# A change to a kernel

A Trainium2 kernel in raw Bass. Each change is traced through the code before it is run; then its result is given, and at the end why.

## The inputs

From the reference program:

~~~python
kernel_name = 'mk_adj_ffn_d1_adj_r2_8a59fe'
~~~

The reference program's inputs, by name, type and shape:

~~~text
x: float32 [8, 2048, 128]
adj: float32 [2048, 2048]
L0_gnn_W: float32 [128, 128]
L0_ffn_router_w: float32 [8, 128]
L0_ffn_w1: float32 [8, 128, 128]
L0_ffn_b1: float32 [8, 128]
L0_ffn_w2: float32 [8, 128, 128]
L0_ffn_b2: float32 [8, 128]
~~~

## The kernel

This version passes the check below. Parts that the changes do not touch are left out, as marked.

~~~python
import concourse.bass as bass
from concourse import mybir
from contextlib import ExitStack
FP32 = mybir.dt.float32
FP32R = mybir.dt.float32r
ALU = mybir.AluOpType
ACT = mybir.ActivationFunctionType
AX = mybir.AxisListType
P = 128
class Plan:
    pass
def wait(eng, semaphore, n):
    if not isinstance(n, int) or n > 0:
        eng.wait_ge(semaphore, n)
def block(m, k):
    return 16 * k + m if k < 8 else 16 * m + k - 120
def gnn_moe_kernel(nc, x, adj, gnn_w, router_w, w1, b1, w2, b2, out):
    B, N, D = x.shape
    E = router_w.shape[0]
    MB = N // P
    CW = 512
    Q = CW // P
    U = 2 * MB
    v = Plan()
    v.x, v.adj, v.gnn_w, v.router_w, v.w1, v.b1, v.w2, v.b2, v.out = x, adj, gnn_w, router_w, w1, b1, w2, b2, out
    v.B, v.N, v.D, v.E, v.MB, v.CW, v.Q, v.U = B, N, D, E, MB, CW, Q, U
# ... lines 27 to 35 left out
    with ctx:
        limit = nc.sbuf_usable_end
        cursor = [nc.sbuf_base]
        def sb(name, shape, dt, at=None):
            c = cursor if at is None else at
            size = 4
            for n in shape[1:]:
                size *= n
            c[0] = (c[0] + 63) // 64 * 64
            t = nc.alloc_sbuf_tensor_at(name, shape, dt, offset=c[0])
            c[0] += size
            return t
        def sem(name):
            return ctx.enter_context(nc.semaphore(name))
        v.banks = [ctx.enter_context(nc.psum_tensor(f"bank{i}", [P, 512], FP32)) for i in range(8)]
# ... lines 51 to 66 left out
        y0_at = cursor[0]
# ... lines 68 to 79 left out
        for i, start in enumerate((y0_at, misc, stage_at[1])):
            at = [start]
            v.low[i] = sb(f"low{i}", [P, N], FP32, at)
            v.up[i] = sb(f"up{i}", [P, MB - 1, P], FP32, at)
            ends[i] = at[0]
        assert ends[0] <= y0_at + (MB // 2) * CW * 4 and ends[2] <= stage_at[1] + 2 * N * 4
        setup_at = [ends[1]]
        v.col_sum = sb("col_sum", [P, MB, P], FP32, setup_at)
        v.deg_low = sb("deg_low", [P, MB, Q], FP32, setup_at)
        v.deg_row = sb("deg_row", [P, MB], FP32, setup_at)
        v.deg_raw = sb("deg_raw", [P, MB], FP32, setup_at)
        v.deg_none = sb("deg_none", [P, MB], FP32, setup_at)
        v.deg_safe = sb("deg_safe", [P, MB], FP32, setup_at)
        at = [setup_at[0]]
# ... lines 94 to 99 stand in the diff
        v.x_var = sb("x_var", [P, U, Q], FP32, at)
        v.x_rstd = sb("x_rstd", [P, U, Q], FP32, at)
        v.y_scale = sb("y_scale", [P, MB, Q], FP32, at)
        assert at[0] <= limit, at
        late = at[0]
        at = [misc]
        v.x_res = sb("x_res", [P, Q, P], FP32, at)
        v.x1 = sb("x1", [P, Q, P], FP32, at)
        v.z = sb("z", [P, Q, P], FP32, at)
        v.res = sb("res", [P, Q, P], FP32, at)
        v.router = sb("router", [P, 5, P], FP32R, at)
        v.z_hl = sb("z_hl", [P, 2, CW], FP32R, at)
        v.stats = sb("stats", [P, Q, 6], FP32, at)
# ... lines 113 to 140 left out
        at = [y0_at]
# ... lines 142 to 162 left out
        assert at[0] <= y0_at, at
        setup, graph, experts = setup_stage(nc, sem, v), graph_stage(nc, sem, v), expert_stage(nc, sem, v)
        with nc.Block() as block_:
# ... lines 166 to 176 left out
            def _(pe):
                setup.tensor(pe)
                graph.tensor(pe)
                experts.tensor(pe)
            @block_.scalar
            def _(act):
                setup.scalar(act)
                graph.scalar(act)
                experts.scalar(act)
            @block_.vector
            def _(dve):
                setup.vector(dve)
                graph.vector(dve)
# ... lines 190 to 198 stand in the diff
    x_var_done = sem("x_var_done")
    x_rstd_done = sem("x_rstd_done")
    y_scale_done = sem("y_scale_done")
    pr.xt_turned = xt_turned = sem("xt_turned")
    pr.xt_copied = xt_copied = sem("xt_copied")
    hw_done = sem("hw_done")
    pr.hw_kept = hw_kept = sem("hw_kept")
    hw_scaled = sem("hw_scaled")
    KEPT_RAW = pr.KEPT_RAW = 4
    y1_made = sem("y1_made")
    y1_hi_done = sem("y1_hi_done")
# ... lines 210 to 222 stand in the diff
    def average_w(pe):
        pe.matmul(ps_p[1][:, 0:P], v.mean_of[:, :], v.gnn_w_sb[:, :], start=True, stop=True).then_inc(w_mean_done, 1)
    def centre_w(dve):
        dve.wait_ge(w_mean_done, 1)
        dve.tensor_tensor(out=v.gnn_w_sb[:, :], in0=v.gnn_w_sb[:, :], in1=ps_p[1][:, 0:P],
                          op=ALU.subtract).then_inc(w_centred, 1)
    def statistics(dve, k):
        raw = v.x_raw[slot(k)]
        dve.wait_ge(x_in[slot(k)], loads_until(k))
        for q in range(Q):
            dve.bn_stats(out=v.x_stats[:, q, :], in_=raw[:, q, :])
        dve.drain()
        for q in range(Q):
            last = dve.bn_aggr(out=v.x_mv[:, q, 0:2], in_=v.x_stats[:, q, :])
        last.then_inc(x_mv_done, 1)
        dve.wait_ge(x_mv_done, k + 1)
        dve.tensor_reduce(out=v.x_var[:, k, :], in_=v.x_mv[:, :, 1:3], axis=AX.X, op=ALU.add).then_inc(x_var_done, 1)
    def invert(pool, ks):
        a, b = ks[0], ks[-1] + 1
        pool.wait_ge(x_var_done, b)
        pool.tensor_tensor(out=v.x_rstd[:, a:b, :].rearrange("p k q -> p (k q)"),
                           in0=v.x_var[:, a:b, :].rearrange("p k q -> p (k q)"), in1=v.neg_half[:, 0:Q * (b - a)],
                           op=ALU.pow).then_inc(x_rstd_done, b - a)
    def scale_kept(pool, k):
        _, m = place(k)
        pool.wait_ge(x_rstd_done, k + 1)
        pool.wait_ge(hw_kept, k + 1)
# ... lines 250 to 252 left out
    def wait_scaled(eng, k):
        eng.wait_ge(hw_scaled, min(k + 1, KEPT_RAW))
        if k >= KEPT_RAW:
            eng.wait_ge(hw_kept, k + 1)
# ... lines 257 to 259 left out
        pool.tensor_scalar(v.y_scale[:, m, :], v.x_rstd[:, k, :], v.d_inv[:, m:m + 1], None,
                           ALU.mult).then_inc(y_scale_done, 1)
    def turn_x(pe, k):
        pe.wait_ge(x_in[slot(k)], loads_until(k))
        wait(pe, xt_copied, k)
        for q in range(Q):
            last = pe.transpose(ps_x[:, q * P:(q + 1) * P], v.x_raw[slot(k)][:, q, :], v.ident[:, :])
        last.then_inc(xt_turned, 1)
    def copy_x(act, k):
        act.wait_ge(xt_turned, k + 1)
        wait(act, hw_done, k - 1)
        act.activation(v.x_t[k % 2][:, :], ps_x[:, :], ACT.Copy).then_inc(xt_copied, 1)
    def project(pe, k):
# ... lines 273 to 282 stand in the diff
            last = pe.matmul(ps_p[k][:, q * P:(q + 1) * P], v.x_t[k % 2][:, q * P:(q + 1) * P], v.gnn_w_sb[:, :],
                             start=True, stop=True)
        last.then_inc(hw_done, 1)
    def keep(act, k):
        _, m = place(k)
        act.wait_ge(hw_done, k + 1)
        if k < KEPT_RAW:
            act.activation(v.hw0[:, m, :], ps_p[k][:, :], ACT.Copy).then_inc(hw_kept, 1)
        else:
            act.wait_ge(x_rstd_done, k + 1)
            for q in range(Q):
                last = act.activation(v.hw0[:, m, q * P:(q + 1) * P], ps_p[k][:, q * P:(q + 1) * P], ACT.Identity,
                                      scale=v.x_rstd[:, k, q:q + 1])
            last.then_inc(hw_kept, 1)
    def scale(dve, k):
# ... lines 298 to 304 left out
        dve.tensor_tensor(out=v.y1_whole[m][:, :].rearrange("p (q f) -> p q f", f=P),
                          in0=ps_p[k][:, :].rearrange("p (q f) -> p q f", f=P),
# ... lines 307 to 316 left out
    pr.load, pr.average_w, pr.centre_w, pr.statistics, pr.invert = load, average_w, centre_w, statistics, invert
    pr.scale_kept, pr.scale_by_d, pr.turn_x, pr.copy_x, pr.project = scale_kept, scale_by_d, turn_x, copy_x, project
    pr.keep, pr.scale, pr.high, pr.low, pr.wait_scaled = keep, scale, high, low, wait_scaled
    return pr
def stage_program(nc, sem, v):
    MB, Q = v.MB, v.Q
    ps_t = [v.banks[2], v.banks[3]]
    st = Plan()
    diag_done = sem("diag_done")
    st.s_turned = s_turned = sem("s_turned")
    st.hi_made = hi_made = sem("hi_made")
    st.lo_made = lo_made = sem("lo_made")
    st.acc_done = sem("acc_done")
    st.stage_out = [sem(f"stage_out{i}") for i in range(2)]
    def column(u):
        return MB - 1 - u
    def n_groups(u):
        return (column(u) + Q - 1) // Q
    def blocks(u, g):
        i = n_groups(u) - 1 - g
# ... lines 337 to 343 stand in the diff
            return FIRST.index((u, g)) + 1
        return st.ops_before[u] + (1 if g is None else 2 + g)
    def turn_index(u, g):
        return turned_first.index((u, g)) if u < 2 else st.groups_before[u] + g
    part_turned = turned_first + [(u, g) for u in range(2, MB) for g in range(n_groups(u))]
    st.ops_until = [max(ops_with(u, g) for g in [None] + list(range(n_groups(u)))) for u in range(MB)]
    def ops_for(u, m):
        return ops_with(u, None if m >= column(u) else n_groups(u) - 1 - m // Q)
    st.ops_for = ops_for
    def direct(u):
        n = column(u)
        if n < 8:
            return v.s_tri[:, 17 * n:16 * n + 16, :]
        return v.s_tri[:, 17 * n - 120:16 * 15 + n - 120 + 1:16, :]
    def diagonal(dve, u):
        n = column(u)
        dve.wait_ge(v.deg_step, v.deg_steps_until(n))
        b = block(n, n)
        dve.scalar_tensor_tensor(out=v.s_tri[:, b, :], in0=v.ident[:, :], scalar=v.deg_neg[:, n:n + 1],
                                 in1=v.s_tri[:, b, :], op0=ALU.mult, op1=ALU.add).then_inc(diag_done, 1)
    def high_direct(act, u):
        n = column(u)
        act.wait_ge(diag_done, u + 1)
        if u == 1:
            act.wait_ge(v.summed, v.all_groups)
        wait(act, st.acc_done, u - 1)
        wait(act, st.stage_out[u % 2], 16 * (u // 2))
        act.activation(v.stage[u % 2][:, 0, n:MB, :], direct(u), ACT.Copy).then_inc(hi_made, 1)
    def low_direct(dve, u):
        n = column(u)
        dve.wait_ge(hi_made, ops_with(u, None))
        dve.tensor_tensor(out=v.stage[u % 2][:, 1, n:MB, :], in0=direct(u),
                          in1=v.stage[u % 2][:, 0, n:MB, :].bitcast(FP32), op=ALU.subtract).then_inc(lo_made, 1)
    def turn_group(pe, u, g):
        n, G = column(u), turn_index(u, g)
        a, b = blocks(u, g)
        if G >= 2:
            pe.wait_ge(lo_made, ops_with(*part_turned[G - 2]))
        for m in range(a, b):
            i = m - a
            last = pe.transpose(ps_t[G % 2][:, i * P:(i + 1) * P], v.s_tri[:, block(n, m), :], v.ident[:, :])
        last.then_inc(s_turned, 1)
    def high_group(act, u, g):
        G = turn_index(u, g)
        a, b = blocks(u, g)
        act.wait_ge(s_turned, G + 1)
        act.activation(v.stage[u % 2][:, 0, a:b, :].rearrange("p m f -> p (m f)"), ps_t[G % 2][:, 0:(b - a) * P],
                       ACT.Copy).then_inc(hi_made, 1)
    def low_group(dve, u, g):
        G = turn_index(u, g)
        a, b = blocks(u, g)
        dve.wait_ge(hi_made, ops_with(u, g))
        dve.tensor_tensor(out=v.stage[u % 2][:, 1, a:b, :].rearrange("p m f -> p (m f)"),
                          in0=ps_t[G % 2][:, 0:(b - a) * P],
                          in1=v.stage[u % 2][:, 0, a:b, :].rearrange("p m f -> p (m f)").bitcast(FP32),
                          op=ALU.subtract).then_inc(lo_made, 1)
    st.n_groups, st.diagonal, st.high_direct, st.low_direct = n_groups, diagonal, high_direct, low_direct
    st.turn_group, st.high_group, st.low_group = turn_group, high_group, low_group
    return st
def setup_stage(nc, sem, v):
    E, MB, CW, Q, N = v.E, v.MB, v.CW, v.Q, v.N
# ... lines 405 to 409 left out
    summed = v.summed = sem("summed")
    relued = v.relued = sem("relued")
    col_added = sem("col_added")
    col_done = sem("col_done")
    zeroed = sem("zeroed")
    deg_step = v.deg_step = sem("deg_step")
    d_ready = v.d_ready = sem("d_ready")
    d_out_made = v.d_out_made = sem("d_out_made")
    y_hi_done = sem("y_hi_done")
    y_lo_done = v.y_lo_done = sem("y_lo_done")
    small_in = v.small_in = sem("small_in")
    v.small_loads = 3
    ROWS = list(range(MB - 1, -1, -1))
    SET = [r % 3 if r < 8 else 3 + (r - 8) % 6 for r in range(MB)]
    HALVES = [(2, 0), (2, 1), (0, 0), (0, 1), (1, 0), (1, 1)]
    FREED_BY = [None, None, None, 0, 1, 2, 3, 4, 5, 5, 6, 6, 7, 7, 8, 9]
    low = low + [v.low[i][:, h * N // 2:(h + 1) * N // 2] for i, h in HALVES]
# ... lines 427 to 446 stand in the diff
        return [a <= n < b for a, b in PARTS].index(True)
    v.deg_steps_until = lambda n: STEPS * part_of(n) + STEPS
    pr = v.pr = project_program(nc, sem, v)
    st = v.st = stage_program(nc, sem, v)
    def jobs(r):
        return range(job_first[r], job_first[r + 1]) if 0 <= r < MB else range(0)
    def row_part(j, a, b):
        if a < 8:
            return s_tri[:, 16 * a + j:16 * (b - 1) + j + 1:16, :]
        return s_tri[:, 16 * j + a - 120:16 * j + b - 120, :]
    def sync(sp):
        for r, j in enumerate(ROWS):
            s = SET[r]
            for k in jobs(r):
                pr.load(sp, k)
            if r >= 3:
                sp.wait_ge(summed, first_group[FREED_BY[r] + 1])
            sp.dma_start(low[s][:, 0:(j + 1) * P], v.adj[j * P:(j + 1) * P, 0:(j + 1) * P]).then_inc(low_in[s], 16)
# ... lines 465 to 470 stand in the diff
        pool.memset(v.mean_of[:, :], 1.0 / P).then_inc(consts_made, 1)
        pool.memset(v.neg_half[:, :], -0.5).then_inc(consts_made, 1)
        pool.memset(v.col_sum[:, MB - 1, :], 0.0).then_inc(consts_made, 1)
        for e in range(E):
            pool.memset(v.rev_iota[:, :, e:e + 1], float(E - e)).then_inc(consts_made, 1)
        pool.wait_ge(consts_made, 5 + E)
        pool.affine_select(out=ident[:, :], in_=ident[:, :], compare_op=ALU.not_equal, fill=1.0,
                           base=0, pattern=[[-1, P]], channel_multiplier=1).then_inc(consts_made, 1)
        def add_columns(j):
            pool.wait_ge(relued, until_row(j))
            wait(pool, col_added, 14 - j)
            for a, b in ((0, min(j, 8)), (8, j)):
                if b > a:
                    into = v.col_sum[:, a:b, :]
                    held = row_part(MB - 1, a, b) if j == MB - 2 else into
                    last = pool.tensor_tensor(out=into, in0=held, in1=row_part(j, a, b), op=ALU.add)
            last.then_inc(col_added, 1)
        def root(p):
            a, b = PARTS[p]
            pool.wait_ge(deg_step, STEPS * p + 4)
            pool.tensor_tensor(out=v.d_inv[:, a:b], in0=v.deg_safe[:, a:b], in1=v.neg_half[:, a:b],
                               op=ALU.pow).then_inc(d_ready, 1)
        for r, j in enumerate(ROWS):
            if r < 4:
                pr.invert(pool, jobs(r))
            for k in jobs(r - 1):
                if k < pr.KEPT_RAW:
                    pr.scale_kept(pool, k)
            if r >= 4 and jobs(r):
# ... lines 500 to 508 stand in the diff
            act.dma_start(v.rwt_sb[:, :], v.router_w.rearrange("e d -> d e")).then_inc(small_in, 16)
            act.dma_start(v.b1_sb[:, :], v.b1.rearrange("e h -> h e")).then_inc(small_in, 16)
        def relu(r, j, g):
            n = first_group[r] + g
            act.wait_ge(summed, n + 1)
            row = row_part(j, Q * g, min(Q * g + Q, j + 1))
            act.activation(row, row, ACT.Relu, accum_out=v.deg_low[:, j, g:g + 1]).then_inc(relued, 1)
        def y_high(m):
            act.wait_ge(d_ready, part_of(m) + 1)
            pr.wait_scaled(act, MB - 1 - m)
            if m < 8:
                act.wait_ge(summed, first_group[12])
# ... lines 521 to 551 stand in the diff
            n = first_group[r] + g
            s = SET[r]
            if g == 0:
                same = [i for i in range(r + 1) if SET[i] == s]
                pe.wait_ge(low_in[s], 16 * len(same))
                if j:
                    pe.wait_ge(up_in[s], 16 * len([i for i in same if ROWS[i]]))
            if n >= 36:
                pe.wait_ge(summed, n - 1)
            elif n >= 3:
                pe.wait_ge(summed, n - 2)
            for k in range(Q * g, min(Q * g + Q, j + 1)):
                src = up[s][:, k, :] if k < j else low[s][:, j * P:(j + 1) * P]
                i = k - Q * g
                last = pe.transpose(ps_a(n)[:, i * P:(i + 1) * P], src, ident[:, :])
            last.then_inc(turned, 1)
        def column_sum(k):
            if k == MB - 2:
                column = s_tri[:, block(MB - 1, k), :]
                pe.wait_ge(relued, until_row(MB - 1))
            else:
                column = v.col_sum[:, k, :]
                wait(pe, col_added, min(14 - k, 14))
# ... lines 575 to 596 stand in the diff
        dve.wait_ge(zeroed, 2)
        def add(r, j, g):
            n = first_group[r] + g
            s = SET[r]
            dve.wait_ge(turned, n + 1)
            a, b = Q * g, min(Q * g + Q, j + 1)
            dve.tensor_tensor(out=row_part(j, a, b),
                              in0=ps_a(n)[:, 0:(b - a) * P].rearrange("p (a f) -> p a f", f=P),
                              in1=low[s][:, a * P:b * P].rearrange("p (a f) -> p a f", f=P),
                              op=ALU.add).then_inc(summed, 1)
        def add_columns(j):
            dve.wait_ge(relued, until_row(j))
            dve.wait_ge(col_added, 14 - j)
            into = v.col_sum[:, 0:j, :]
            dve.tensor_tensor(out=into, in0=into, in1=row_part(j, 0, j), op=ALU.add).then_inc(col_added, 1)
        def degrees(p):
            a, b = PARTS[p]
            first = STEPS * p
            dve.wait_ge(relued, until_row(a))
            dve.tensor_reduce(out=v.deg_row[:, a:b], in_=v.deg_low[:, a:b, :], axis=AX.X, op=ALU.add).then_inc(deg_step, 1)
            dve.wait_ge(deg_step, first + 1)
            dve.wait_ge(col_done, MB - a)
            dve.tensor_tensor(out=v.deg_raw[:, a:b], in0=ps_d[p][:, a:b], in1=v.deg_row[:, a:b], op=ALU.add).then_inc(deg_step, 1)
            dve.wait_ge(deg_step, first + 2)
            dve.tensor_scalar(v.deg_none[:, a:b], v.deg_raw[:, a:b], 0.0, None, ALU.is_le).then_inc(deg_step, 1)
            dve.wait_ge(deg_step, first + 3)
            dve.scalar_tensor_tensor(out=v.deg_safe[:, a:b], in0=v.deg_raw[:, a:b], scalar=0.5, in1=v.deg_none[:, a:b],
                                     op0=ALU.mult, op1=ALU.add).then_inc(deg_step, 1)
            dve.wait_ge(deg_step, first + 4)
            dve.tensor_scalar(v.deg_neg[:, a:b], v.deg_safe[:, a:b], -2.0, None, ALU.mult).then_inc(deg_step, 1)
        def outward():
            dve.wait_ge(d_ready, len(PARTS))
            dve.tensor_scalar(v.d_out[:, :], v.d_inv[:, :], -0.5, None, ALU.mult).then_inc(d_out_made, 1)
        def y_low(m):
            dve.wait_ge(y_hi_done, MB - m)
            dve.scalar_tensor_tensor(out=v.y0_lo[:, m, :], in0=v.hw0[:, m, :], scalar=v.d_inv[:, m:m + 1],
# ... lines 633 to 668 stand in the diff
def graph_stage(nc, sem, v):
    B, E, MB, CW, Q, U, T = v.B, v.E, v.MB, v.CW, v.Q, v.U, v.T
    ident, pr, st = v.ident, v.pr, v.st
    acc = [v.banks[0], v.banks[1]]
    ps_z, ps_r = v.banks[6], v.banks[7]
    acc_done = st.acc_done
    stage_in = [sem(f"stage_in{i}") for i in range(2)]
    evicted = sem("evicted")
    x_res_in = sem("x_res_in")
    x1_done = sem("x1_done")
    mv_done = sem("mv_done")
    var_done = sem("var_done")
    rstd_done = sem("rstd_done")
# ... lines 682 to 714 left out
    def jobs(u):
        return [MB + 2 * (u - 8), MB + 2 * (u - 8) + 1] if 8 <= u < MB else []
# ... lines 717 to 725 left out
    def landed(eng, sems, u):
        if u > MB:
            eng.wait_ge(sems[1], 16 * (u - MB))
        elif u > 0:
            eng.wait_ge(sems[0], 16 * u)
    def sync(sp):
# ... lines 732 to 741 left out
        def load_x(u):
            wait(sp, x1_done, u)
# ... lines 744 to 751 left out
        sp.wait_ge(v.summed, v.all_groups)
        for u in range(U):
# ... lines 754 to 758 left out
            for k in jobs(u + 1):
                pr.load(sp, k)
# ... lines 761 to 773 left out
    def tensor(pe):
        def turn_z(u):
            pe.wait_ge(z_done, u + 1)
            wait(pe, z_lo_done, u)
# ... lines 778 to 780 left out
        def route(u):
# ... lines 782 to 787 left out
            if i == 0:
                wait(pe, logits_turned, u // 4)
# ... lines 790 to 792 left out
        def between(u, i):
            ks = jobs(u)
            groups = range(st.n_groups(u + 1)) if u + 1 < MB else range(0)
            if i == 2:
                if ks:
                    pr.turn_x(pe, ks[0])
                for g in groups[0:2]:
                    st.turn_group(pe, u + 1, g)
            if ks and i == 6:
                pr.project(pe, ks[0])
                pr.turn_x(pe, ks[1])
            if ks and i == 9:
                pr.project(pe, ks[1])
            if i == 12:
                if u > 2:
                    turn_z(u - 1)
                for g in groups[2:4]:
                    st.turn_group(pe, u + 1, g)
# ... lines 811 to 813 left out
                turn_z(0)
            if u == 2 and i == 14:
                route(0)
            if u == 3 and i == 3:
                turn_z(1)
            if u == 3 and i == 11:
                route(1)
        def products(u, m, s, out, i):
            h = half(u)
            y_hi, y_lo = (v.y0_hi[:, m, :], v.y0_lo[:, m, :]) if h == 0 else (v.y1[m][:, 0, :], v.y1[m][:, 1, :])
            s_hi, s_lo = v.stage[s][:, 0, m, :], v.stage[s][:, 1, m, :]
            pe.matmul(out[:, :], s_hi, y_hi, start=(i == 0), stop=False)
            pe.matmul(out[:, :], s_hi, y_lo, start=False, stop=False)
# ... lines 827 to 834 stand in the diff
            if part == 1:
                pe.wait_ge(v.summed, v.all_groups)
            if part == 2:
                pe.wait_ge(v.relued, v.all_groups)
            for m in range(MB - 1, 7, -1) if part < 2 else range(7, -1, -1):
                if u == 0:
# ... lines 841 to 851 stand in the diff
                s = u % 2
                order = range(MB - 1, -1, -1)
            else:
                s = (u + 1) % 2
                if node_block(u) >= 2:
                    pe.wait_ge(stage_in[s], 16 * (node_block(u) // 2))
                order = range(MB)
            wait(pe, evicted, u - 1)
            out = acc[u % 2]
            for i, m in enumerate(order):
                if h == 0:
                    pe.wait_ge(st.lo_made, st.ops_for(u, m))
                if u == MB:
# ... lines 865 to 869 left out
    def scalar(act):
        def evict(u):
            act.wait_ge(acc_done, u + 1)
            wait(act, res_done, u)
# ... lines 874 to 876 left out
        def copy_z(u):
            act.wait_ge(zt_done, u + 1)
            wait(act, logits_done, u)
# ... lines 880 to 893 left out
        for u in range(U):
            ahead = u + 1 < MB
            ks = jobs(u)
            if u and u != 2:
                evict(u - 1)
            if ahead and u:
                st.high_direct(act, u + 1)
            for g in range(4):
# ... lines 902 to 906 left out
                if ks and g < 2:
                    pr.copy_x(act, ks[g])
                if ks and g >= 2:
                    pr.high(act, ks[g - 2])
                if u and ahead and g < st.n_groups(u + 1):
                    st.high_group(act, u + 1, g)
# ... lines 913 to 921 left out
    def gpsimd(pool):
        def finish_unit(u):
# ... lines 924 to 927 left out
            wait(pool, zt_done, u)
# ... lines 929 to 934 left out
            pool.tensor_tensor(out=v.res[:, :, :], in0=v.x1[:, :, :], in1=v.z[:, :, :], op=ALU.add).then_inc(res_done, 1)
        pool.wait_ge(v.summed, v.all_groups)
# ... lines 937 to 946 left out
        for u in range(U):
            if u:
                finish_unit(u - 1)
            if jobs(u + 1):
                pr.invert(pool, jobs(u + 1))
                for k in jobs(u + 1):
# ... lines 953 to 961 left out
    def vector(dve):
        def mid(u):
            dve.wait_ge(evicted, u + 1)
            dve.wait_ge(x_res_in, 16 * (u + 1))
            dve.tensor_tensor(out=v.x1[:, :, :], in0=v.x1[:, :, :], in1=v.x_res[:, :, :], op=ALU.add).then_inc(x1_done, 1)
# ... lines 967 to 970 left out
            wait(dve, z_done, u)
# ... lines 972 to 975 left out
            dve.tensor_scalar(v.var_eps[:, :], v.mv[:, :, 1], v.EPS, None, ALU.add).then_inc(var_done, 1)
# ... lines 977 to 980 left out
        def turn_logits(batch):
            dve.wait_ge(logits_done, 4 * batch + 4)
            wait(dve, gate_turned, batch)
            dve.transpose(v.gate_parts[:, :, :].rearrange("p t c -> p (t c)"), ps_r[:, :]).then_inc(logits_turned, 1)
            dve.wait_ge(logits_turned, batch + 1)
            dve.tensor_tensor(out=v.logits[:, :, :], in0=v.gate_parts[:, :, 0:E], in1=v.gate_parts[:, :, E:2 * E],
                              op=ALU.add).then_inc(logits_added, 1)
# ... lines 988 to 990 left out
        def largest(batch, n):
# ... lines 992 to 996 left out
            if n == 0:
                wait(dve, exp_done, batch)
# ... lines 999 to 1002 left out
        def first_of(batch, n):
# ... lines 1004 to 1013 left out
            if n == 0:
                dve.scalar_tensor_tensor(out=v.others[:, :, :], in0=chosen[:, :, :], scalar=-3.0e38, in1=values[:, :, :],
                                         op0=ALU.mult, op1=ALU.add).then_inc(route_step, 1)
                dve.wait_ge(route_step, k + 6)
        def add_picked(batch):
            first = STEPS * batch + STEPS_A
            dve.tensor_tensor(out=v.same[:, :, :], in0=v.is_1st[:, :, :], in1=v.is_2nd[:, :, :],
                              op=ALU.add).then_inc(route_step, 1)
            dve.wait_ge(exp_done, batch + 1)
            dve.tensor_reduce(out=v.sum_all[:, :], in_=v.expo[:, :, :], axis=AX.X, op=ALU.add)
# ... lines 1024 to 1027 left out
            dve.tensor_reduce(out=v.sum_top[:, :], in_=v.picked[:, :, :], axis=AX.X, op=ALU.add).then_inc(route_step, 1)
# ... lines 1029 to 1044 left out
        def turn_gates(batch):
# ... lines 1046 to 1048 left out
            else:
                wait(dve, gate_out[0], 64 * batch)
# ... lines 1051 to 1054 left out
        def routing(u):
# ... lines 1056 to 1062 left out
            for part, *of in mine:
                part(batch, *of)
# ... lines 1065 to 1067 left out
        for u in range(U):
            ahead = u + 1 < MB
            ks = jobs(u)
            if u > 2:
                mid(u - 1)
            if ahead and u:
                st.low_direct(dve, u + 1)
            for g in range(4):
# ... lines 1076 to 1081 left out
                if u and ahead and g < st.n_groups(u + 1):
                    st.low_group(dve, u + 1, g)
# ... lines 1084 to 1093 left out
            for k in jobs(u + 1):
                pr.statistics(dve, k)
# ... lines 1096 to 1102 left out
def graph_tail(parts, t):
    for part, *of in parts.get(t, []):
        part(*of)
def expert_stage(nc, sem, v):
    E, MB, CW, Q, U, R = v.E, v.MB, v.CW, v.Q, v.U, v.R
    ps_h = [v.banks[2], v.banks[3]]
    ps_o = [v.banks[0], v.banks[1]]
    ps_t = v.banks[5]
# ... lines 1111 to 1136 left out
    ps_half = [v.banks[5], v.banks[6]]
# ... lines 1138 to 1143 left out
    def weights_high(act):
        for i, high in enumerate((v.w1_hi, v.w2_hi)):
# ... lines 1146 to 1174 left out
    def load_unit(sp, h, s, u):
# ... lines 1176 to 1181 left out
        for half in range(2):
            first = half * E // 2
            wait(sp, gated_done, E * (u - 2) + first + E // 2 if not known else 0)
# ... lines 1185 to 1187 left out
            if half == 0:
                wait(sp, h_done, E * u - E)
                sp.dma_start(v.z_e[s][:, :, :].bitcast(FP32),
                             v.z_dram[bass.ds(u, 1)].rearrange("a p h n -> (a p) h n")).then_inc(z_in[s], 16)
        wait(sp, o_done, E * u - 2 * E + 1)
        for rows, part in (((0, 2 * E), (E, 3 * E)), ((2 * E, 3 * E), (E, 2 * E))):
            sp.dma_start(v.c_parts[s][rows[0]:rows[1], :].bitcast(FP32),
                         unit_gates[:, part[0]:part[1], :].rearrange("a e n -> (a e) n")).then_inc(c_in[s], 16)
        wait(sp, fin_done, u - 1)
        sp.dma_start(v.r_e[s][:, :],
                     v.res_dram[bass.ds(u, 1)].rearrange("a p n -> (a p) n")).then_inc(r_in[s], 16)
    def load_first(sp):
        for stored, count in v.half_stores[0]:
            sp.wait_ge(stored, count)
# ... lines 1202 to 1204 left out
    def sync(sp):
# ... lines 1206 to 1209 left out
        for stored, count in v.half_stores[1]:
            sp.wait_ge(stored, count)
# ... lines 1212 to 1239 left out
    def tensor(pe):
        def up_product(s, u, e):
# ... lines 1242 to 1245 left out
            wait(pe, gelu_done, t - 1)
# ... lines 1247 to 1249 left out
        def down_product(s, u, e):
            t = E * u + e
            if e == 0:
                wait(pe, ot_copied, u - 1)
# ... lines 1254 to 1261 left out
        def turn_out(u):
            pe.wait_ge(ot_copied, u + 1)
            wait(pe, fin_done, u)
# ... lines 1265 to 1270 left out
        def body(h, s, u):
            known = isinstance(u, int)
            for e in range(E):
# ... lines 1274 to 1276 left out
                elif not (known and u == 0):
# ... lines 1278 to 1292 left out
    def scalar(act):
        def gelu(u, e):
            t = E * u + e
            act.wait_ge(h_done, t + 1)
            wait(act, gated_done, t - R + 1)
            act.activation(v.act_h[e % R][:, :], ps_h[e % 2][:, :], ACT.Gelu,
                           bias=v.b1_sb[:, e:e + 1]).then_inc(gelu_done, 1)
        def high(u, e):
            t = E * u + e
            act.wait_ge(gated_done, t + 1)
            wait(act, o_done, t - R + 1)
            act.activation(v.g_hi[e % R][:, :], v.gated[e % R][:, :], ACT.Copy).then_inc(hi_done, 1)
        def copy_out(u, s):
            act.wait_ge(o_done, E * u + E)
            wait(act, o_turned, u)
            act.activation(v.o_t[:, :], ps_o[s][:, :], ACT.Copy).then_inc(ot_copied, 1)
        def body(h, s, u):
            known = isinstance(u, int)
            for e in range(E):
# ... lines 1312 to 1314 left out
                elif not (known and u == 0):
# ... lines 1316 to 1327 left out
    def vector(dve):
        def scale(u, s, e):
# ... lines 1330 to 1333 left out
            wait(dve, hi_done, t - R + 1)
# ... lines 1335 to 1340 left out
        def finish(u, s):
            dve.wait_ge(o_turned, u + 1)
            dve.wait_ge(r_in[s], 8 * u + (16 - 8 * s))
            wait(dve, stored[s], 8 * u - 8 * s)
            dve.tensor_tensor(out=v.fin[s][:, :], in0=ps_t[:, :], in1=v.r_e[s][:, :], op=ALU.add).then_inc(fin_done, 1)
        def body(h, s, u):
            known = isinstance(u, int)
            for e in range(E):
# ... lines 1349 to 1351 left out
                elif not (known and u == 0):
# ... lines 1353 to 1361 left out
        for i in range(2):
            dve.wait_ge(half_turned, i + 1)
            dve.tensor_tensor(out=v.fin[1][:, i * HW:(i + 1) * HW], in0=ps_half[i][:, 0:HW],
                              in1=v.r_e[1][:, i * HW:(i + 1) * HW], op=ALU.add).then_inc(half_done, 1)
# ... lines 1366 to 1383 left out
~~~

## The check

Each version is built for the chip and then run in the instruction-level simulator with its race detector on. The run must end, and the outputs must be finite and agree with the reference within bounds. A version can fail by a data race, a semaphore race, a deadlock, NaN or inf, wrong values, a read of memory that it has not written, or a refusal by the build. The simulator fills memory that was never written with NaN and refuses most reads of bytes that still belong to an earlier tile.

## Change 1, to the kernel above

~~~diff
--- before.py
+++ after.py
@@ -94,6 +94,8 @@
         v.x_raw = [sb(f"x_raw{i}", [P, Q, P], FP32, at) for i in range(2)]
         early = [stage_at[0]]
         v.x_raw += [sb(f"x_raw{i}", [P, Q, P], FP32, early) for i in (2, 3)]
+        last_raw = [y0_at]
+        v.x_raw += [sb(f"x_raw{i}", [P, Q, P], FP32, last_raw) for i in (4, 5)]
         v.x_t = [sb(f"x_t{i}", [P, CW], FP32, at) for i in range(2)]
         v.x_stats = sb("x_stats", [P, Q, 6], FP32, at)
         v.x_mv = sb("x_mv", [P, Q, 3], FP32, at)
@@ -190,9 +192,10 @@
                 experts.vector(dve)
 def project_program(nc, sem, v):
     Q, CW, MB = v.Q, v.CW, v.MB
-    ps_x, ps_p = v.banks[4], [v.banks[5] if k % 2 or k >= v.MB else v.banks[3] for k in range(v.U)]
+    BANK = [3 if k in (0, 2, 4, 6) else 6 if k in (12, 14) else 5 for k in range(v.U)]
+    ps_x, ps_p = v.banks[4], [v.banks[b] for b in BANK]
     pr = Plan()
-    x_in = [sem(f"x_in{i}") for i in range(4)]
+    x_in = [sem(f"x_in{i}") for i in range(6)]
     w_mean_done = sem("w_mean_done")
     w_centred = sem("w_centred")
     pr.x_mv_done = x_mv_done = sem("x_mv_done")
@@ -210,13 +213,18 @@
     pr.y1_lo_done = y1_lo_done = sem("y1_lo_done")
     def place(k):
         return (0, MB - 1 - k) if k < MB else (1, k - MB)
+    SLOT = [k % 4 if k < 12 else (0, 1, 5, 4)[k - 12] if k < MB else k % 2 for k in range(v.U)]
     def slot(k):
-        return k % 4 if k < MB else k % 2
+        return SLOT[k]
     def loads_until(k):
-        return 16 * (k // 4 + 1) if k < MB else 16 * (MB // 4 + (k - MB) // 2 + 1)
+        return 16 * SLOT[:k + 1].count(SLOT[k])
+    def last_before(names, k):
+        return max([i + 1 for i in range(k) if names[i] == names[k]] + [0])
     def load(sp, k):
         h, m = place(k)
-        free = k - 3 if k < MB else k - 1
+        if k in (14, 15):
+            sp.wait_ge(v.summed, v.until_tenth)
+        free = last_before(SLOT, k)
         wait(sp, xt_turned, free)
         wait(sp, x_mv_done, free)
         sp.dma_start(v.x_raw[slot(k)][:, :, :], v.x_units[h, m]).then_inc(x_in[slot(k)], 16)
@@ -273,10 +281,8 @@
         pe.wait_ge(xt_copied, k + 1)
         if k == 0:
             pe.wait_ge(w_centred, 1)
-        elif k < MB:
-            wait(pe, hw_kept, k - 1)
-        elif k == MB:
-            pe.wait_ge(hw_kept, k)
+        elif k <= MB:
+            wait(pe, hw_kept, last_before(BANK, k))
         else:
             pe.wait_ge(y1_made, k - MB)
         for q in range(Q):
@@ -337,7 +343,7 @@
         return Q * i, min(Q * i + Q, column(u))
     st.groups_before = [sum(n_groups(i) for i in range(u)) for u in range(MB + 1)]
     st.ops_before = [u + st.groups_before[u] for u in range(MB + 1)]
-    FIRST = [(0, None), (0, 0), (0, 1), (1, None), (1, 0), (1, 1), (0, 2), (0, 3), (1, 2), (1, 3)]
+    FIRST = [(0, 0), (0, 1), (0, None), (1, None), (1, 0), (1, 1), (0, 2), (1, 2), (0, 3), (1, 3)]
     turned_first = [part for part in FIRST if part[1] is not None]
     def ops_with(u, g):
         if u < 2:
@@ -427,20 +433,20 @@
     up = up + [v.up[i][:, h * MB // 2:h * MB // 2 + MB // 2 - 1, :] for i, h in HALVES]
     PARTS = [(8, 16), (0, 8)]
     STEPS = 5
-    LAST = 6
-    PARTS_AT = {14: ((0, 1),), 8: ((1, None), (1, 0), (1, 1)), 7: ((0, 2),), 5: ((0, 3),), 3: ((1, 2),), 1: ((1, 3),)}
-    RELU_AT = {13: 2, 12: 1, 11: 0}
-    ADD_AT = {13: 4, 11: 3, 10: 2, 9: 1}
-    JOBS = [2, 2, 2, 2, 1, 1, 1, 1, 1, 1, 1, 1, 0, 0, 0, 0]
+    LAST = 9
+    ROWS_APART = 12
+    JOBS = [2, 2, 2, 2, 0, 0, 0, 1, 1, 1, 1, 0, 0, 0, 0, 0]
+    EARLY = sum(JOBS)
     job_first = [sum(JOBS[:r]) for r in range(MB + 1)]
     def ps_a(n):
         return v.banks[(0, 1, 6)[n % 3] if n < 36 else (1, 6)[n % 2]]
     v.acc_free = 34
-    ps_d = [v.banks[2], v.banks[7]]
+    ps_d = [v.banks[7], v.banks[7]]
     def n_groups(j):
         return j // Q + 1
     first_group = [sum(n_groups(j) for j in ROWS[:r]) for r in range(MB + 1)]
     v.all_groups = first_group[MB]
+    v.until_tenth = first_group[11]
     def until_row(j):
         return first_group[MB - j]
     def part_of(n):
@@ -465,6 +471,8 @@
             if j:
                 sp.dma_start(up[s][:, 0:j, :],
                              v.adj[0:j * P, j * P:(j + 1) * P].rearrange("(i p) n -> p i n", p=P)).then_inc(up_in[s], 16)
+        for k in range(EARLY, MB):
+            pr.load(sp, k)
     def gpsimd(pool):
         pool.memset(ident[:, :], 0.0).then_inc(consts_made, 1)
         pool.memset(v.one_col[:, :], 1.0).then_inc(consts_made, 1)
@@ -500,9 +508,12 @@
                 pr.invert(pool, jobs(r))
             if LAST <= j <= MB - 2:
                 add_columns(j)
-            if r == 10:
+            if r == 9:
                 root(0)
+        pr.invert(pool, [EARLY])
         root(1)
+        for k in range(EARLY + 1, MB):
+            pr.invert(pool, [k])
     def scalar(act):
         act.dma_start(v.gnn_w_sb[:, :], v.gnn_w).then_inc(small_in, 16)
         with nc.allow_non_contiguous_dma(reason="small transposed constants"):
@@ -521,31 +532,57 @@
             act.activation(v.y0_hi[:, m, :], v.hw0[:, m, :], ACT.Identity,
                            scale=v.d_inv[:, m:m + 1]).then_inc(y_hi_done, 1)
         act.wait_ge(zeroed, 1)
-        for r, j in enumerate(ROWS):
+        for r, j in enumerate(ROWS[:ROWS_APART]):
             for k in jobs(r):
                 pr.copy_x(act, k)
-            if r > 12:
-                continue
             for g in range(n_groups(j)):
                 relu(r, j, g)
-            for k in jobs(r):
-                if k:
+            for k in jobs(r) if r < 4 else range(r - 1, r) if r in (8, 9, 10, 11) else range(7, 8) if r == 4 else ():
+                if k and r < 4:
                     pr.keep(act, k - 1)
-        act.wait_ge(pr.xt_turned, MB)
-        act.wait_ge(pr.x_mv_done, MB)
-        st.high_direct(act, 0)
-        st.high_group(act, 0, 0)
-        for m in range(MB - 1, -1, -1):
-            y_high(m)
-            if m in RELU_AT:
-                relu(MB - 1 - RELU_AT[m], RELU_AT[m], 0)
-            if m == 7:
-                pr.keep(act, MB - 1)
-            for u, g in PARTS_AT.get(m, ()):
-                if g is None:
-                    st.high_direct(act, u)
-                else:
-                    st.high_group(act, u, g)
+                elif r >= 4:
+                    pr.keep(act, k)
+            if r in (5, 6):
+                st.high_group(act, 0, r - 5)
+            if r == 10:
+                st.high_direct(act, 0)
+                y_high(15)
+                y_high(14)
+        y_high(13)
+        y_high(12)
+        relu(12, 3, 0)
+        y_high(11)
+        relu(13, 2, 0)
+        y_high(10)
+        relu(14, 1, 0)
+        y_high(9)
+        relu(15, 0, 0)
+        st.high_direct(act, 1)
+        st.high_group(act, 1, 0)
+        y_high(8)
+        st.high_group(act, 1, 1)
+        pr.copy_x(act, 12)
+        act.wait_ge(pr.xt_turned, EARLY)
+        act.wait_ge(pr.x_mv_done, EARLY)
+        st.high_group(act, 0, 2)
+        y_high(7)
+        pr.keep(act, 12)
+        pr.copy_x(act, 13)
+        y_high(6)
+        st.high_group(act, 1, 2)
+        pr.keep(act, 13)
+        pr.copy_x(act, 14)
+        y_high(5)
+        y_high(4)
+        st.high_group(act, 0, 3)
+        pr.keep(act, 14)
+        pr.copy_x(act, 15)
+        y_high(3)
+        st.high_group(act, 1, 3)
+        pr.keep(act, 15)
+        y_high(2)
+        y_high(1)
+        y_high(0)
     def tensor(pe):
         pe.wait_ge(consts_made, 6 + E)
         def turn(r, j, g):
@@ -575,22 +612,27 @@
             pe.matmul(ps_d[part_of(k)][:, k:k + 1], column, v.one_col[:, :], start=True, stop=True).then_inc(col_done, 1)
         pe.wait_ge(small_in, 16 * v.small_loads)
         pr.average_w(pe)
-        for r, j in enumerate(ROWS):
+        for r, j in enumerate(ROWS[:ROWS_APART]):
             for k in jobs(r):
                 pr.turn_x(pe, k)
-                if k:
+                if k and k != 8:
                     pr.project(pe, k - 1)
+            if r in (4, 11):
+                pr.project(pe, 7 if r == 4 else 11)
             for g in range(n_groups(j)):
                 turn(r, j, g)
-            if j + 2 < MB and r < 13:
-                column_sum(j + 2)
-            if r == 13:
-                pr.project(pe, MB - 1)
-        pe.wait_ge(deg_step, 2)
-        pe.wait_ge(pr.hw_kept, MB - 1)
-        for g in range(2):
-            st.turn_group(pe, 0, g)
-        v.column_sum = column_sum
+            if r == 5:
+                pe.wait_ge(relued, until_row(MB - 1))
+                st.turn_group(pe, 0, 0)
+            if r == 6:
+                pe.wait_ge(pr.hw_kept, 7)
+                st.turn_group(pe, 0, 1)
+                for k in (14, 13, 12):
+                    column_sum(k)
+            if r == 8:
+                for k in (11, 10, 9, 8):
+                    column_sum(k)
+        v.column_sum, v.turn_last = column_sum, turn
     def vector(dve):
         dve.memset(v.deg_low[:, :, :], 0.0).then_inc(zeroed, 1)
         dve.memset(v.x_mv[:, :, 2:3], v.EPS).then_inc(zeroed, 1)
@@ -633,36 +675,61 @@
                                      in1=v.y0_hi[:, m, :].bitcast(FP32), op0=ALU.mult,
                                      op1=ALU.subtract).then_inc(y_lo_done, 1)
         pr.centre_w(dve)
-        for r, j in enumerate(ROWS):
-            if r < 9:
-                for k in jobs(r):
-                    pr.statistics(dve, k)
+        for r, j in enumerate(ROWS[:ROWS_APART]):
+            for k in jobs(r):
+                pr.statistics(dve, k)
             for g in range(n_groups(j)):
                 add(r, j, g)
-            if r >= 9:
-                for k in jobs(r):
-                    pr.statistics(dve, k)
-            if r == 9:
+            if r in (5, 6):
+                st.low_group(dve, 0, r - 5)
+            if r == 8:
                 degrees(0)
                 for u in range(2):
                     st.diagonal(dve, u)
-            if r == 11:
-                add_columns(5)
-        st.low_direct(dve, 0)
-        st.low_group(dve, 0, 0)
-        for m in range(MB - 1, -1, -1):
-            y_low(m)
-            if m in ADD_AT:
-                add_columns(ADD_AT[m])
-            for u, g in PARTS_AT.get(m, ()):
-                if g is None:
-                    st.low_direct(dve, u)
-                else:
-                    st.low_group(dve, u, g)
-                if (u, g) == (1, 0):
-                    degrees(1)
-            if m == 3:
-                outward()
+            if r == 9:
+                add_columns(8)
+            if r == 10:
+                st.low_direct(dve, 0)
+                y_low(15)
+                y_low(14)
+        y_low(13)
+        y_low(12)
+        add_columns(7)
+        add(12, 3, 0)
+        y_low(11)
+        add_columns(6)
+        add(13, 2, 0)
+        y_low(10)
+        add_columns(5)
+        add(14, 1, 0)
+        y_low(9)
+        add_columns(4)
+        add(15, 0, 0)
+        st.low_direct(dve, 1)
+        st.low_group(dve, 1, 0)
+        y_low(8)
+        add_columns(3)
+        add_columns(2)
+        add_columns(1)
+        st.low_group(dve, 1, 1)
+        pr.statistics(dve, 12)
+        degrees(1)
+        st.low_group(dve, 0, 2)
+        y_low(7)
+        pr.statistics(dve, 13)
+        y_low(6)
+        st.low_group(dve, 1, 2)
+        pr.statistics(dve, 14)
+        y_low(5)
+        y_low(4)
+        st.low_group(dve, 0, 3)
+        pr.statistics(dve, 15)
+        y_low(3)
+        st.low_group(dve, 1, 3)
+        y_low(2)
+        y_low(1)
+        outward()
+        y_low(0)
     stage = Plan()
     stage.sync, stage.gpsimd, stage.tensor, stage.scalar, stage.vector = sync, gpsimd, tensor, scalar, vector
     return stage
@@ -827,8 +894,51 @@
             last = pe.matmul(out[:, :], s_lo, y_hi, start=False, stop=(i == MB - 1))
             if i == MB - 1:
                 last.then_inc(acc_done, 1)
-        turns = [{12: ((1, 0), (1, 1))}, {14: ((0, 2),), 11: ((0, 3),)}, {6: ((1, 2),), 3: ((1, 3),)},
-                 {5: ((2, 0), (2, 1)), 2: ((2, 2), (2, 3))}]
+        def after_first(u, m):
+            if u == 0 and m >= 8:
+                if m == 14:
+                    v.turn_last(12, 3, 0)
+                if m == 12:
+                    v.turn_last(13, 2, 0)
+                if m == 11:
+                    v.turn_last(14, 1, 0)
+                    st.turn_group(pe, 1, 0)
+                    st.turn_group(pe, 1, 1)
+                if m == 10:
+                    v.turn_last(15, 0, 0)
+            elif m >= 8:
+                if m == 15:
+                    pr.turn_x(pe, 12)
+                if m == 13:
+                    for k in range(7, -1, -1):
+                        v.column_sum(k)
+                if m == 12:
+                    pr.project(pe, 12)
+                    pr.turn_x(pe, 13)
+                if m == 11:
+                    st.turn_group(pe, 0, 2)
+                if m == 10:
+                    pr.project(pe, 13)
+                    pr.turn_x(pe, 14)
+                if m == 9:
+                    st.turn_group(pe, 1, 2)
+            elif u == 0:
+                if m == 7:
+                    pr.project(pe, 14)
+                    pr.turn_x(pe, 15)
+                if m == 6:
+                    st.turn_group(pe, 0, 3)
+                if m == 5:
+                    pr.project(pe, 15)
+                if m == 4:
+                    st.turn_group(pe, 1, 3)
+            else:
+                if m == 5:
+                    st.turn_group(pe, 2, 0)
+                    st.turn_group(pe, 2, 1)
+                if m == 2:
+                    st.turn_group(pe, 2, 2)
+                    st.turn_group(pe, 2, 3)
         pe.wait_ge(v.summed, v.acc_free)
         for part in range(4):
             u = part % 2
@@ -841,11 +951,7 @@
                     pe.wait_ge(v.y_lo_done, MB - m)
                 pe.wait_ge(st.lo_made, st.ops_for(u, m))
                 products(u, m, u, acc[u], MB - 1 - m)
-                for unit_of, g in turns[part].get(m, ()):
-                    st.turn_group(pe, unit_of, g)
-            if part == 0:
-                for k in range(4, -1, -1):
-                    v.column_sum(k)
+                after_first(u, m)
         for u in range(2, U):
             h = half(u)
             if h == 0:
~~~

### Trace

1. The hunks in order.
   - SBUF: `x_raw` 4 and 5 are placed at `y0_at`.
   - `project_program`: BANK table (3, 5, 6), six `x_in` semaphores, `SLOT` table, `last_before`, and a `summed` wait for loads 14 and 15.
   - `project`: the `hw_kept` wait now comes from BANK.
   - `FIRST`: reordered.
   - Setup constants: LAST=9, ROWS_APART=12, new JOBS, EARLY, `ps_d` in bank 7 for both parts, `until_tenth`.
   - sync: loads 12..15 come after all rows. gpsimd: `root(0)` at r 9, inverts 12..15 at the end.
   - scalar: new order of `keep`, `copy_x`, `relu`, `y_high` and stage parts.
   - tensor and vector: rows 12..15 moved out of the loop, projects and column sums moved.
   - Graph tensor: `after_first` replaces `turns`.

2. Constants. MB=16, Q=4, U=32. `first_group` = 0,4,8,12,16,19,22,25,28,30,32,34,36,37,38,39,40. JOBS gives jobs(0..3)=0..7, jobs(4..6) empty, jobs(7)=[8], jobs(8)=[9], jobs(9)=[10], jobs(10)=[11], jobs(11) empty, EARLY=12. `until_tenth` is 34.

3. Do `x_raw` 4 and 5 hit live data? They take bytes 0..4095 from `y0_at`, which is the first half of `low[0]`, i.e. set 5. Set 5 serves row r=10 only, groups 32 and 33. `sp.wait_ge(v.summed, v.until_tenth)` demands 34, so its adds are done, and each add waited on `turned`. Sets 0 and 5 are finished. If these bytes become `y0_hi` blocks 0 and 1, their writes come after `pr.keep(act, 15)`, which waits `hw_done` 16 and `x_rstd_done` 16, hence after both readers of every raw slot.

4. Slots. k=12 takes slot 0, last user 8, so the load waits 9 turns and 9 statistics. k=13 waits 10. k=16 takes slot 0 after k=12 and waits 13; its `loads_until` is 16*5=80 (uses 0,4,8,12,16). Slots 2 and 3 end with k=10 and 11. `high_group(act, 0, 2)` writes stage 0 blocks 4..7, over slot 3, after `act.wait_ge(pr.xt_turned, EARLY)` and the same on `x_mv_done`. The counts agree.

5. Banks. k=12 goes to bank 6 with no `hw_kept` wait, since no earlier k uses it. Its earlier user is group 39. `project(12)` stands in part 1, behind `pe.wait_ge(v.summed, v.all_groups)`, so the add of group 39 has read it. k=14 waits 13. Bank 3 passes from k=6 to turn G=1 behind `pe.wait_ge(pr.hw_kept, 7)`. Bank 5: k=8 waits 8, k=9 waits 9, k=10 waits 10, k=11 waits 11, k=13 waits 12, k=15 waits 14. These waits count keeps, so the ACT order must match.

6. Projects by row on PE. r=0..3 issue projects 0..6. r=4 issues 7. r=7 turns 8 with no project (`k != 8`). r=8 turns 9 and issues project 8, r=9 project 9, r=10 project 10, r=11 project 11.

7. Keeps by row on ACT: `range(r - 1, r) if r in (8, 9, 10, 11) else range(7, 8) if r == 4`. r=0..3 give `keep(k - 1)`, so 0..6. r=4 gives keep(7). r=8 gives range(7, 8), so keep(7) again. r=9 gives keep(8), r=10 keep(9), r=11 keep(10). Later calls are keep 12, 13, 14, 15. Does any other line call keep(11)? The printed scalar program has none, and the graph stage's printed jobs start at 16. keep(11) is absent and keep(7) is doubled.

8. Does this deadlock? `hw_kept` reaches 8 at r=4, then 9, 10, 11, 12 at r=8..11, then 16. Projects 9, 10, 11 and 13 wait 9, 10, 11 and 12, all reached. The total is the right 16, so `wait_scaled` passes everywhere and the run goes on.

9. Is it a race in bank 5? The second keep(7) waits for `hw_done` 8, which does not order it after project 8. But on ACT it follows `relu(8, 7, g)`, which waits `summed` up to 30. Those adds wait `turned` 30, and those transposes are issued after project 8. The Trainium skill's TensorE page says matmuls start and complete in program order, so project 8 has landed. The next writer, project 9, waits `hw_kept` 9, which is that very keep. The same chain holds for r=9, 10, 11. Every access is ordered; what is wrong is which data are read.

10. The data. The second keep(7) writes block m=8 with project 8's product and rstd 7. keep(8) writes m=7 from project 9, keep(9) writes m=6 from project 10, keep(10) writes m=5 from project 11. Block m=4, place(11), is written by nobody. `y_high(4)` and `y_low(4)` both read `v.hw0[:, 4, :]`.

11. What stands in `hw0[:, 4, :]`? Its allocation is left out. Its printed writer for k>=4 is `keep` alone; `scale_kept` is called only for k < 4. If nothing else ever used those bytes they hold the simulator's NaN fill. The printed aliases with the setup rows are bounded by `ends[0] <= y0_at + (MB // 2) * CW * 4`, eight blocks of one y0 tensor. If `hw0` lay over those, the bytes would still belong to an earlier tile, and the simulator refuses most such reads. In either case `y_high(4)` reads a block of `hw0` that no keep has written.

12. Remaining order. FIRST is (0,0),(0,1),(0,None),(1,None),(1,0),(1,1),(0,2),(1,2),(0,3),(1,3). ACT issues that order, and so does DVE; PE turns G=0..7 in the matching order. `turn_last(12)` waits `summed` 35. The add of row 12 follows `y_low(12)`, which of the two roots needs only `root(0)`. `column_sum(8)` waits `col_added` 6, which the pool's rows 14..9 supply. `ps_d` part 1 writes columns 0..7 of bank 7 long after `degrees(0)` read 8..15, since y values depend on it. No cycle shows.

13. Weighing. The certain fault is the keep sequence: keep(7) twice, keep(11) never, with counts that still add up, so nothing blocks and no access is unordered. Its first visible effect is the read of the unwritten block 4 by `y_high(4)`. A report as an unwritten read is the alternative. The forecast is NaN.

Verdict before the run: it produces NaN or inf (chance of passing: 4 in 100).

### Result

The version deadlocked.

~~~text
DeadlockException: Deadlock detected!
simulate(): machine quiescent with 47 timeline(s) still parked — deadlock:
  core 0 I-1761: parked on SemWait { wait: SyncWait { sync_type: semaphore, id: 146, ant_name: Some("hw_kept"), wait_mode: sem_ge_imm, wait_value: Some(10), wait_reg: None }, receive_overhead_ns: 29 }
  core 0 I-261: parked on SemWait { wait: SyncWait { sync_type: semaphore, id: 120, ant_name: Some("summed"), wait_mode: sem_ge_imm, wait_value: Some(32), wait_reg: None }, receive_overhead_ns: 0 }
  core 0 I-5440: parked on SemWait { wait: SyncWait { sync_type: semaphore, id: 120, ant_name: Some("summed"), wait_mode: sem_ge_imm, wait_value: Some(31), wait_reg: None }, receive_overhead_ns: 8 }
  core 0 I-6810: parked on SemWait { wait: SyncWait { sync_type: semaphore, id: 123, ant_name: Some("col_done"), wait_mode: sem_ge_imm, wait_value: Some(8), wait_reg: None }, receive_overhead_ns: 7 }
[cut]
~~~

## Trying a fix

The `col_done` line asks for 8: `degrees(0)` on DVE, a wait of `MB - a` = 16 - 8. The changed PE loop issues columns 14, 13, 12 at r 6 and 11..8 at r 8, only 7. The removed `column_sum(j + 2)` gave column 15 at r 2. DVE stops before row 9. ACT likely owns `summed` 31 (group 30), sync `summed` 32, and PE `hw_kept` 10 (project 10) after the r 8 keep left 9; the message is cut and names no engines. A repair must supply `column_sum(15)` before `degrees(0)`; beside 14 it needs no new wait, and `col_done` reaches 16 for `degrees(1)`. Lowering the wait would leave `ps_d` column 15 unwritten. Step 7's separate slip is mended too: `range(r - 1, r)` keeps 7..10 where 8..11 are due.

~~~diff
--- before.py
+++ after.py
@@ -538,5 +538,5 @@
             for g in range(n_groups(j)):
                 relu(r, j, g)
-            for k in jobs(r) if r < 4 else range(r - 1, r) if r in (8, 9, 10, 11) else range(7, 8) if r == 4 else ():
+            for k in jobs(r) if r < 4 else range(r, r + 1) if r in (8, 9, 10, 11) else range(7, 8) if r == 4 else ():
                 if k and r < 4:
                     pr.keep(act, k - 1)
@@ -628,5 +628,5 @@
                 pe.wait_ge(pr.hw_kept, 7)
                 st.turn_group(pe, 0, 1)
-                for k in (14, 13, 12):
+                for k in (15, 14, 13, 12):
                     column_sum(k)
             if r == 8:
~~~

Column 15 raises the count before `degrees(0)` to 8 and the total to 16. Its zero operand is covered by the `consts_made` wait. Keeps now run 0..15 once each; keep(8) to keep(11) follow projects 8 to 11, which PE issues in the same rows, and their inverses precede them on Pool. Project 13 then waits for the true keep(11). The remaining risk is a race or alias in left-out lines that the deadlock hid; a pass is likely. Chance of passing: 85 in 100.

The patched version passed the check.

The run confirms both patched lines together in the simulator; neither hunk was run alone, and the patched version was not run on a chip. It is a cure: the missing `column_sum(15)` is restored, and each keep from 0 to 15 is issued once. No wait was lowered; the only waits that differ stand inside the four `keep` calls and follow their new index. No part of the change is given up. That the deadlock alone hid the keep slip rests on the code.

## Why change 1 failed

The rule is the code's own semaphore arithmetic: a wait for a count needs increments that add up to that count, none of them held behind the wait itself. Before the change `column_sum(j + 2)` began with column 15 and had made eight calls by r = 9, where `degrees(0)` stood. The later columns 7 to 0 cannot help, since they stand behind `pe.wait_ge(v.summed, v.all_groups)`, which needs DVE.

The second fault has another rule: a count of `hw_kept` tells how many keeps ran, not which, so each block needs its own keep.

A chip would hang on the first fault too: the Trainium skill's page on debugging hangs lists unsatisfiable semaphore waits as a cause.

The trace in hindsight. Step 12 went wrong. It checked what `column_sum(8)` waits for and which columns of bank 7 are read, then wrote "No cycle shows" without counting what `column_sum` increments. It even named `degrees(0)` as reading 8..15, while the new calls before it write only 8..14. Setting `dve.wait_ge(col_done, MB - a)` beside the 3 + 4 calls would have shown the gap. Step 8's "the run goes on" and step 13's "nothing blocks" rested on `hw_kept` alone.

Steps 7 and 10 found a real second fault in the code, but most of it lies behind the stop. By the code only the second `keep(7)` is reached; the place where `keep(11)` is missing and the y reads of the wrong or unwritten blocks are not. Its effect on the values was therefore never run, and step 13 ranked it first wrongly. The patched version does not have it: `range(r, r + 1)` gives keeps 8, 9, 10 and 11.

To carry over. When a loop that raises a semaphore is rewritten as explicit lists, count, for each wait on that semaphore, the increments that do not stand behind it, and compare the listed indices with those of the removed loop. A fault already found elsewhere does not replace that count.
